# A change to a kernel

A Trainium2 kernel in raw Bass. Each change is traced through the code before it is run; then its result is given, and at the end why.

## The inputs

From the reference program:

~~~python
kernel_name = 'mk_sandwich_d1_jaxref_r8_333c8b'
~~~

The reference program's inputs, by name, type and shape:

~~~text
L0_attn_hidden_states: float32 [2, 1024, 512]
L0_attn_Wq: float32 [512, 4096]
L0_attn_Wk: float32 [512, 1024]
L0_attn_Wv: float32 [512, 1024]
L0_attn_Wo: float32 [4096, 512]
L0_ffn_w1: float32 [1376, 512]
L0_ffn_w2: float32 [1376, 512]
L0_ffn_w3: float32 [512, 1376]
~~~

## The kernel

This version passes the check below. Parts that the changes do not touch are left out, as marked.

~~~python
from contextlib import ExitStack
import numpy as np
import concourse.bass as bass
from concourse import mybir
F32 = mybir.dt.float32
F16 = mybir.dt.float16
BF16 = mybir.dt.bfloat16
ALU = mybir.AluOpType
ACT = mybir.ActivationFunctionType
AX = mybir.AxisListType
P = 128
HID = 512
NC = HID // P
HEADS, KVH = 32, 8
GRP = HEADS // KVH
BATCH, SEQ, WIN = 2, 1024, 64
TILES = BATCH * SEQ // P
TPB = SEQ // P
STEP = 4
TURNS = KVH * TILES
STEPS = TURNS // STEP
FFN = 1376
FC = (FFN + P - 1) // P
FLAST = FFN - (FC - 1) * P
QW = GRP * P
KVW = 2 * P
WW = QW + KVW + HID
WSCALE = 256.0
HSCALE = 16.0
ATT_SCALE = float(P) ** -0.5
EPS = 1e-5
MASKED = -1e30
BLK = 64
# ... lines 34 to 37 left out
CODE = np.array([-1.0, -0.6961928009986877, -0.5250730514526367, -0.39491748809814453,
# ... lines 39 to 41 left out
BOUND = ((CODE[:-1] + CODE[1:]) * np.float32(0.5)).astype(np.float32)
DELTA = (CODE[1:] - CODE[:-1]).astype(np.float32)
class Tile:
    def __init__(self, i, p):
        self.i, self.p = i, p
    def real(self):
        return not isinstance(self.i, int) or 0 <= STEP * self.i + self.p < TURNS
    def back(self, lag):
        q = self.p - lag
        return Tile(self.i + q // STEP, q % STEP) if q // STEP else Tile(self.i, q)
    def count(self):
        return self.i * STEP + (self.p + 1)
def wait_tile(eng, sem, t, back=0):
    v = t.count() - back
    if isinstance(v, int) and v <= 0:
        return
    eng.wait_ge(sem, v)
def turns(eng, last_lag, turn):
    for p in range(STEP):
        turn(Tile(0, p))
    with eng.Fori(1, STEPS) as i:
        for p in range(STEP):
            turn(Tile(i, p))
    for p in range(last_lag):
        turn(Tile(STEPS, p))
def layer(nc, x, wq, wk, wv, wo, wf, cosc, sinc, winmask, causal, cumsum, identc, keepc, dq, out):
# ... lines 68 to 77 left out
    with ExitStack() as whole:
        def sbw(name, shape, dt):
            return whole.enter_context(nc.sbuf_tensor(name, shape, dt))
        def sem(name):
            return whole.enter_context(nc.semaphore(name))
# ... lines 83 to 86 left out
        bank = [whole.enter_context(nc.psum_tensor(f"bank{j}", [P, 512], F32)) for j in range(8)]
# ... lines 88 to 94 left out
def attention(nc, sem, bank, rows, xh, xl, ident, stats, x_rows, wq_v, wk_v, wv_v, wo_v, wf_v, wf_p, dq_v, dq_p,
              cosc, sinc, winmask, causal, cumsum, identc, keepc):
    with ExitStack() as ctx:
        def sb(name, shape, dt=F32):
            return ctx.enter_context(nc.sbuf_tensor(name, shape, dt))
        xn = sb("xn", [P, STEP, HID])
        xshift = sb("xshift", [P, TILES])
        cos = sb("cos", [P, 2, STEP, P // 2])
        sin = sb("sin", [P, 2, STEP, 2, P // 2])
# ... lines 104 to 122 left out
        kc = sb("kc", [P, 2, P])
        ks = sb("ks", [P, 2, P])
        kabs = sb("kabs", [P, 2, P])
        kneg = sb("kneg", [P, 2, P])
        gh = sb("gh", [P, 2, P], F16)
        gl = sb("gl", [P, 2, P], F16)
        ke = sb("ke", [P, 2, P])
        ked = sb("ked", [P, 2, P])
        edT = sb("edT", [P, 2, 130])
        kt = sb("kt", [P, 2, P])
        ktT = sb("ktT", [P, 2, P])
        krT = sb("krT", [P, 4, WIN])
        va = sb("va", [P, 4, P])
        vm = sb("vm", [P, 4, P])
        sr = sb("sr", [P, 2, P])
        su = sb("su", [P, P])
        em = sb("em", [P, 2, 1])
        kmx = sb("kmx", [P, 2, 1])
        nkm = sb("nkm", [P, 2, 1])
        ksum = sb("ksum", [P, 2, 1])
        rks = sb("rks", [P, 2, 1])
        qmx = sb("qmx", [P, 2, GRP])
        nqm = sb("nqm", [P, 2, GRP])
        qsum = sb("qsum", [P, 2, GRP])
        rq = sb("rq", [P, 2, GRP])
        pmx = sb("pmx", [P, 2, GRP])
        npm = sb("npm", [P, 2, GRP])
        psm = sb("psm", [P, 2, GRP])
        rp = sb("rp", [P, 2, GRP])
        f_raw = sb("f_raw", [P, NF4_PIECE])
# ... lines 153 to 158 left out
        f_acc = sb("f_acc", [P, NF4_PIECE])
        f_dq = sb("f_dq", [P, NF4_PIECE])
        PQ, PKV, X0, X1, SC, SM, PO, PW = bank
        names = """q_done kv_done small_done qrT_done at_done sc_done pt_done u_done qsT_done ktT_done o_done
            wo_done v_ev ke_ev e1_ev l1_ev q_exp dec_ev krT_ev qrT_ev p_exp ktT_ev oT_ev
            kmx_d nkm_d kabs_ev kneg_d krope_d g_d gl_d rks_d kt_d qmx_d nqm_d qrope_d rq_d qt_d pmx_d npm_d
            rp_d am_d pa_d su_d em_d sr_d acc_d qrope_p krope_p qn_p pn_p
            wqk_sc wqk_hi wqk_lo wo_sc wo_hi wo_lo raw_a raw_b consts z_id
            x_st x_mv x_var x_sd x_rs x_shift x_norm x_turned x_hi x_lo zeroed id_in
# ... lines 168 to 170 left out
        def part_of(job, part):
            lo, hi = part_columns[part]
            src = raw_qkv[:, lo:hi] if part < 3 else raw_o[:]
            kind, n = ("wqk", job * 3 + (part + 1)) if part < 3 else ("wo", job + 1)
            return src, lo, hi, s[kind + "_sc"], s[kind + "_hi"], s[kind + "_lo"], n
# ... lines 176 to 182 left out
            def load_x(g):
                ts = slice(g * STEP, (g + 1) * STEP)
                sp.dma_start(rows[:, ts, :], x_rows[:, ts, :]).then_inc(x_in[g], 16)
            def load_weights(c, k, job):
                if not (isinstance(job, int) and job == 0):
                    sp.wait_ge(s["wqk_lo"], job * 3)
                sp.dma_start(raw_qkv[:, 0:QW], wq_v[c, k]).then_inc(s["raw_a"], 16)
                sp.dma_start(raw_qkv[:, QW:QW + P], wk_v[c, k]).then_inc(s["raw_a"], 16)
                sp.dma_start(raw_qkv[:, QW + P:], wv_v[c, k]).then_inc(s["raw_a"], 16)
                if not (isinstance(job, int) and job == 0):
                    sp.wait_ge(s["wo_lo"], job)
                sp.dma_start(raw_o[:], wo_v[c, k]).then_inc(s["raw_b"], 16)
            def load_piece(i, n):
                if not (isinstance(i, int) and i == 0):
                    sp.wait_ge(s["f_nrmd"], n)
                sp.dma_start(f_raw[:], wf_p[:, i, :]).then_inc(s["f_in"], 16)
            def store_piece(i):
                sp.wait_ge(s["f_dqd"], i + 1)
                sp.dma_start(dq_p[:, i, :], f_dq[:]).then_inc(s["f_out"], 16)
# ... lines 202 to 231 left out
        def _(pool):
            nc.gpsimd.memset(vm[:], 0.0).then_inc(s["z_id"], 1)
            def rotate_q(t):
                r = t.p % 2
                wait_tile(pool, s["qrope_d"], t)
                nc.gpsimd.tensor_tensor(qc[:, r, :], qc[:, r, :], qs[:, r, :], ALU.add).then_inc(s["qrope_p"], 1)
            def rotate_k(t):
                r = t.p % 2
                wait_tile(pool, s["krope_d"], t)
                nc.gpsimd.tensor_tensor(kc[:, r, :], kc[:, r, :], ks[:, r, :], ALU.add).then_inc(s["krope_p"], 1)
            def softmax_q(t):
                r = t.p % 2
                wait_tile(pool, s["rq_d"], t)
                v = qe[:, r, :].rearrange("p (h n) -> p h n", h=GRP)
                nc.gpsimd.tensor_tensor(v, v, rq[:, r, :].unsqueeze(2).to_broadcast([P, GRP, P]),
                                        ALU.mult).then_inc(s["qn_p"], 1)
            def softmax_p(t):
                r = t.p % 2
                wait_tile(pool, s["rp_d"], t)
                v = pr[:, r, :].rearrange("p (h n) -> p h n", h=GRP)
                nc.gpsimd.tensor_tensor(v, v, rp[:, r, :].unsqueeze(2).to_broadcast([P, GRP, P]),
                                        ALU.mult).then_inc(s["pn_p"], 1)
            def split_low(job, part):
                src, lo, hi, _, high, low, n = part_of(job, part)
                pool.wait_ge(high, n)
                nc.gpsimd.tensor_tensor(wl[:, job % 8, lo:hi], src, wh[:, job % 8, lo:hi], ALU.subtract).then_inc(low, 1)
            def nf4_add(t):
                for k in NF4_STEPS[t.p]:
                    pool.wait_ge(s["f_sd"], t.i * 15 + (k + 1))
                    if k == 1:
                        if not (isinstance(t.i, int) and t.i == 0):
                            pool.wait_ge(s["f_dqd"], t.i)
                        nc.gpsimd.tensor_tensor(f_acc[:], f_s[:, 0, :], f_s[:, 1, :], ALU.add).then_inc(s["f_ad"], 1)
                    elif k > 1:
                        pool.wait_ge(s["f_ad"], t.i * 14 + (k - 1))
                        nc.gpsimd.tensor_tensor(f_acc[:], f_acc[:], f_s[:, k % 8, :], ALU.add).then_inc(s["f_ad"], 1)
            def split_wo(job):
                src, lo, hi, scaled, high, _, n = part_of(job, 3)
                pool.wait_ge(s["raw_b"], (job + 1) * 16)
                nc.gpsimd.tensor_scalar(src, src, WSCALE, None, ALU.mult).then_inc(scaled, 1)
                pool.wait_ge(scaled, n)
                nc.gpsimd.tensor_copy(wh[:, job % 8, lo:hi], src).then_inc(high, 1)
                split_low(job, 3)
# ... lines 275 to 278 left out
            def clear(g):
                nc.gpsimd.memset(acc[:, g * STEP:(g + 1) * STEP, :], 0.0).then_inc(s["zeroed"], 1)
# ... lines 281 to 298 left out
        def _(act):
            def k_exps(t):
                r = t.p % 2
                wait_tile(act, s["kv_done"], t)
                wait_tile(act, s["krope_d"], t)
                wait_tile(act, s["o_done"], t, 3)
                nc.scalar.activation(va[:, t.p, :], PKV[:, P:2 * P], ACT.Copy, scale=0.5 / WSCALE)
                nc.scalar.activation(vm[0:WIN, t.p, :], PKV[0:WIN, P:2 * P], ACT.Copy, scale=0.5 / WSCALE)
                nc.scalar.activation(vm[WIN:P, (t.p + 1) % 4, :], PKV[WIN:P, P:2 * P], ACT.Copy, scale=0.5 / WSCALE)\
                    .then_inc(s["v_ev"], 1)
                wait_tile(act, s["nkm_d"], t)
                nc.scalar.activation(ke[:, r, :], PKV[:, 0:P], ACT.Exp, bias=nkm[:, r, :], scale=1.0 / WSCALE,
                                     accum_out=ksum[:, r, :]).then_inc(s["ke_ev"], 1)
                nc.scalar.activation(kabs[:, r, :], PKV[:, 0:P], ACT.Abs, scale=1.0 / WSCALE).then_inc(s["kabs_ev"], 1)
                wait_tile(act, s["kabs_ev"], t)
                nc.scalar.activation(kabs[:, r, :], kabs[:, r, :], ACT.Exp, scale=-1.0).then_inc(s["e1_ev"], 1)
                wait_tile(act, s["e1_ev"], t)
                nc.scalar.activation(kabs[:, r, :], kabs[:, r, :], ACT.Ln, bias=1.0).then_inc(s["l1_ev"], 1)
            def q_exps(t):
                r = t.p % 2
                wait_tile(act, s["qrope_d"], t)
                wait_tile(act, s["qsT_done"], t, 2)
                for h in range(GRP):
                    last = nc.scalar.activation(qe[:, r, h * P:(h + 1) * P], PQ[:, h * P:(h + 1) * P], ACT.Exp,
                                                bias=nqm[:, r, h:h + 1], scale=1.0 / WSCALE,
                                                accum_out=qsum[:, r, h:h + 1])
                last.then_inc(s["q_exp"], 1)
            def decays(t):
                r = t.p % 2
                wait_tile(act, s["small_done"], t)
                nc.scalar.activation(krT[:, 1 - r, :], SM[:, 260:260 + WIN], ACT.Copy)
                wait_tile(act, s["sc_done"], t, 1)
                nc.scalar.activation(krT[:, 2 + r, :], SM[:, 260 + WIN:260 + P], ACT.Copy).then_inc(s["krT_ev"], 1)
                nc.scalar.activation(ked[:, r, :], SM[:, 0:P], ACT.Exp, scale=-1.0)
                wait_tile(act, s["qt_d"], t, 2)
                wait_tile(act, s["sr_d"], t, 1)
                nc.scalar.activation(edT[:, r, :], SM[:, P:P + 130], ACT.Exp).then_inc(s["dec_ev"], 1)
            def copy_qrT(t):
                wait_tile(act, s["qrT_done"], t)
                wait_tile(act, s["sc_done"], t, 2)
                nc.scalar.activation(qrT[:, t.p % 2].rearrange("p b h n -> p h b n"),
                                     X0[:].rearrange("p (h b n) -> p h b n", h=GRP, b=2), ACT.Copy)\
                    .then_inc(s["qrT_ev"], 1)
            def p_exps(t):
                r = t.p % 2
                wait_tile(act, s["npm_d"], t)
                wait_tile(act, s["pt_done"], t, 2)
                for j in range(GRP):
                    last = nc.scalar.activation(pr[:, r, j * P:(j + 1) * P], SC[:, j * P:(j + 1) * P], ACT.Exp,
                                                bias=npm[:, r, j:j + 1], scale=ATT_SCALE,
                                                accum_out=psm[:, r, j:j + 1])
                last.then_inc(s["p_exp"], 1)
            def copy_ktT(t):
                wait_tile(act, s["ktT_done"], t)
                nc.scalar.activation(ktT[:, t.p % 2, :], SM[:, 0:P], ACT.Copy).then_inc(s["ktT_ev"], 1)
            def nf4_abs(t):
                i = t.i
                if t.p == 0:
                    act.wait_ge(s["f_in"], i * 16 + 16)
                    if isinstance(i, int) and i == 0:
                        act.wait_ge(s["f_rest"], 35)
                    else:
                        act.wait_ge(s["f_maxd"], i)
                    nc.scalar.activation(f_abs[:], f_raw[:], ACT.Abs).then_inc(s["f_absd"], 1)
            def split_high(i, job, part):
                src, lo, hi, scaled, high, _, n = part_of(job, part)
                if part == 0:
                    act.wait_ge(s["raw_a"], (job + 1) * 48)
                if part == 3:
                    act.wait_ge(s["raw_b"], (job + 1) * 16)
                nc.scalar.activation(src, src, ACT.Copy, scale=WSCALE).then_inc(scaled, 1)
                if not (isinstance(i, int) and i <= 0):
                    act.wait_ge(s["q_done"] if part < 3 else s["wo_done"], i * STEP)
                act.wait_ge(scaled, n)
                nc.scalar.activation(wh[:, job % 8, lo:hi], src, ACT.Copy).then_inc(high, 1)
            def copy_o(t):
                wait_tile(act, s["o_done"], t)
                wait_tile(act, s["wo_done"], t, 2)
                nc.scalar.activation(oT[:, t.p % 2].rearrange("p h b n -> p b h n"),
                                     PO[:].rearrange("p (b h n) -> p b h n", b=2, h=GRP), ACT.Copy)\
                    .then_inc(s["oT_ev"], 1)
            def turn(t):
# ... lines 381 to 383 left out
                if l1.real():
                    q_exps(l1)
                    decays(l1)
                if t.real():
                    k_exps(t)
                    nf4_abs(t)
                if l1.real():
                    copy_qrT(l1)
                    p_exps(l1)
                if t.real():
                    split_high(t.i, t.i + NC, t.p)
# ... lines 395 to 397 left out
            def x_deviation(g):
                ts = slice(g * STEP, (g + 1) * STEP)
                act.wait_ge(s["x_var"], g + 1)
                nc.scalar.activation(sd[:, ts], sd[:, ts], ACT.Sqrt).then_inc(s["x_sd"], 1)
            x_deviation(0)
            for g in range(TILES // STEP):
                ts = range(g * STEP, (g + 1) * STEP)
                act.wait_ge(s["x_shift"], g + 1)
                for t in ts:
                    if t >= STEP:
                        act.wait_ge(s["x_turned"], t - STEP + 1)
                    nc.scalar.activation(xn[:, t % STEP, :], rows[:, t, :], ACT.Identity, scale=rs[:, t:t + 1],
                                         bias=xshift[:, t:t + 1]).then_inc(s["x_norm"], 1)
                if g + 1 < TILES // STEP:
                    x_deviation(g + 1)
                for t in ts:
                    act.wait_ge(s["x_turned"], t + 1)
                    nc.scalar.activation(xh[:, :, t, :], x_bank[t % 4][:].rearrange("p (c n) -> p c n", c=NC),
                                         ACT.Copy).then_inc(s["x_hi"], 1)
                for part in range(3):
                    split_high(-1, g, part)
# ... lines 419 to 421 left out
        def _(dve):
            nc.vector.memset(sr[:], 0.0).then_inc(s["sr_d"], 1)
            cos_b = lambda t, n: cos[:, t.i % 2, t.p, :].unsqueeze(1).to_broadcast([P, n, P // 2])
            sin_b = lambda t, half, n: sin[:, t.i % 2, t.p, half, :].unsqueeze(1).to_broadcast([P, n, P // 2])
            def rope(t, src, n, dc, ds, done):
                s4 = src.rearrange("p (h a n) -> p h a n", h=n, a=2)
                d4 = ds.rearrange("p (h a n) -> p h a n", h=n, a=2)
                nc.vector.tensor_tensor(dc.rearrange("p (h n) -> p h n", n=P // 2),
                                        src.rearrange("p (h n) -> p h n", n=P // 2), cos_b(t, 2 * n), ALU.mult)
                nc.vector.tensor_tensor(d4[:, :, 0, :], s4[:, :, 1, :], sin_b(t, 0, n), ALU.mult)
                nc.vector.tensor_tensor(d4[:, :, 1, :], s4[:, :, 0, :], sin_b(t, 1, n), ALU.mult).then_inc(done, 1)
            def use_k(t):
                r = t.p % 2
                wait_tile(dve, s["kv_done"], t)
                nc.vector.tensor_reduce(kmx[:, r, :], PKV[:, 0:P], AX.X, ALU.max).then_inc(s["kmx_d"], 1)
                nc.vector.tensor_scalar(kneg[:, r, :], PKV[:, 0:P], 0.0, 1.0 / WSCALE, ALU.min, ALU.mult)\
                    .then_inc(s["kneg_d"], 1)
                wait_tile(dve, s["kmx_d"], t)
                nc.vector.tensor_scalar(nkm[:, r, :], kmx[:, r, :], -1.0 / WSCALE, None, ALU.mult).then_inc(s["nkm_d"], 1)
                wait_tile(dve, s["small_done"], t, 2)
                rope(t, PKV[:, 0:P], 1, kc[:, r, :], ks[:, r, :], s["krope_d"])
            def log_decay(t):
                r = t.p % 2
                wait_tile(dve, s["l1_ev"], t)
                wait_tile(dve, s["kneg_d"], t)
                wait_tile(dve, s["small_done"], t, 2)
                nc.vector.tensor_tensor(gh[:, r, :], kneg[:, r, :], kabs[:, r, :], ALU.subtract)
                nc.vector.tensor_tensor(kneg[:, r, :], kneg[:, r, :], kabs[:, r, :], ALU.subtract).then_inc(s["g_d"], 1)
            def low_decay(t):
                r = t.p % 2
                wait_tile(dve, s["g_d"], t)
                nc.vector.tensor_tensor(gl[:, r, :], kneg[:, r, :], gh[:, r, :], ALU.subtract).then_inc(s["gl_d"], 1)
            def use_q(t):
                r = t.p % 2
                wait_tile(dve, s["q_done"], t)
                nc.vector.tensor_reduce(qmx[:, r, :], PQ[:].rearrange("p (h n) -> p h n", h=GRP), AX.X, ALU.max)\
                    .then_inc(s["qmx_d"], 1)
                wait_tile(dve, s["qmx_d"], t)
                nc.vector.tensor_scalar(nqm[:, r, :], qmx[:, r, :], -1.0 / WSCALE, None, ALU.mult).then_inc(s["nqm_d"], 1)
                wait_tile(dve, s["qrT_done"], t, 2)
                rope(t, PQ[:], GRP, qc[:, r, :], qs[:, r, :], s["qrope_d"])
            def gla_k(t):
                r = t.p % 2
                wait_tile(dve, s["ke_ev"], t)
                nc.vector.reciprocal(rks[:, r, :], ksum[:, r, :]).then_inc(s["rks_d"], 1)
                wait_tile(dve, s["rks_d"], t)
                wait_tile(dve, s["dec_ev"], t)
                wait_tile(dve, s["u_done"], t, 2)
                nc.vector.scalar_tensor_tensor(out=kt[:, r, :], in0=ke[:, r, :], scalar=rks[:, r, :], in1=ked[:, r, :],
                                               op0=ALU.mult, op1=ALU.mult).then_inc(s["kt_d"], 1)
            def gla_q(t):
                r = t.p % 2
                wait_tile(dve, s["qsT_done"], t)
                wait_tile(dve, s["dec_ev"], t)
                wait_tile(dve, s["o_done"], t, 2)
                nc.vector.tensor_tensor(qtT[:, r].rearrange("p h b n -> p h (b n)"),
                                        X0[:].rearrange("p (h n) -> p h n", h=GRP),
                                        edT[:, r, 0:P].unsqueeze(1).to_broadcast([P, GRP, P]), ALU.mult)\
                    .then_inc(s["qt_d"], 1)
            def q_sums(t):
                r = t.p % 2
                wait_tile(dve, s["q_exp"], t)
                wait_tile(dve, s["qn_p"], t, 2)
                nc.vector.reciprocal(rq[:, r, :], qsum[:, r, :]).then_inc(s["rq_d"], 1)
            def p_max(t):
                r = t.p % 2
                wait_tile(dve, s["sc_done"], t)
                nc.vector.tensor_reduce(pmx[:, r, :], SC[:].rearrange("p (h n) -> p h n", h=GRP), AX.X, ALU.max)\
                    .then_inc(s["pmx_d"], 1)
                wait_tile(dve, s["pmx_d"], t)
                nc.vector.tensor_scalar(npm[:, r, :], pmx[:, r, :], -ATT_SCALE, None, ALU.mult).then_inc(s["npm_d"], 1)
            def p_sums(t):
                r = t.p % 2
                wait_tile(dve, s["p_exp"], t)
                wait_tile(dve, s["pn_p"], t, 2)
                nc.vector.reciprocal(rp[:, r, :], psm[:, r, :]).then_inc(s["rp_d"], 1)
            def mask_gla(t):
                wait_tile(dve, s["at_done"], t)
                wait_tile(dve, s["pa_d"], t, 1)
                nc.vector.tensor_tensor(am[:], X1[:], cau[:], ALU.mult).then_inc(s["am_d"], 1)
            def add_gla(t):
                wait_tile(dve, s["pt_done"], t)
                wait_tile(dve, s["am_d"], t)
                wait_tile(dve, s["o_done"], t, 2)
                nc.vector.tensor_tensor(pa[:, t.p % 2, :], X1[:], am[:], ALU.add).then_inc(s["pa_d"], 1)
            def state(t):
                r, nxt = t.p % 2, t.back(-1)
                wait_tile(dve, s["u_done"], t)
                nc.vector.tensor_tensor(su[:], SM[:, 0:P], sr[:, r, :], ALU.add).then_inc(s["su_d"], 1)
                if not nxt.real():
                    return
                wait_tile(dve, s["dec_ev"], nxt)
                scale = edT[:, 1 - r, P:P + 1]
                if nxt.p == 0:
                    nc.vector.tensor_tensor(em[:, 0, :], scale, keep[:, nxt.i % 2:nxt.i % 2 + 1] if isinstance(nxt.i, int)
                                            else keep[:].unsqueeze(2)[:, nxt.i % 2, :], ALU.mult).then_inc(s["em_d"], 1)
                    dve.wait_ge(s["em_d"], nxt.i)
                    scale = em[:, 0, :]
                wait_tile(dve, s["su_d"], t)
                nc.vector.tensor_scalar(sr[:, 1 - r, :], su[:], edT[:, r, P - 1:P], scale, ALU.mult, ALU.mult)\
                    .then_inc(s["sr_d"], 1)
            def add_out(t):
                if isinstance(t.i, int) and t.i == 0 and t.p == 0:
                    dve.wait_ge(s["zeroed"], TILES // STEP)
                wait_tile(dve, s["wo_done"], t)
                a = acc[:].rearrange("p (g q) n -> p g q n", q=STEP)[:, t_index(t), t.p, :]
                nc.vector.tensor_tensor(a, PW[:], a, ALU.add).then_inc(s["acc_d"], 1)
            def nf4_blocks(i):
                dve.wait_ge(s["f_absd"], i + 1)
                fmax = f_max[:, i % 2, :]
                nc.vector.tensor_reduce(fmax, f_abs[:].rearrange("p (b n) -> p b n", n=BLK), AX.X, ALU.max)\
                    .then_inc(s["f_maxd"], 1)
                dve.wait_ge(s["f_maxd"], i + 1)
                nc.vector.scalar_tensor_tensor(out=f_safe[:], in0=fmax, scalar=0.0, in1=fmax,
                                               op0=ALU.is_equal, op1=ALU.add).then_inc(s["f_safed"], 1)
                dve.wait_ge(s["f_safed"], i + 1)
                nc.vector.reciprocal(f_rec[:], f_safe[:]).then_inc(s["f_recd"], 1)
            def nf4(t):
# ... lines 540 to 548 left out
                for k in NF4_STEPS[t.p]:
                    if k >= 8:
                        dve.wait_ge(s["f_ad"], i * 14 + max(k - 8, 1))
                    elif not (isinstance(i, int) and i == 0):
                        dve.wait_ge(s["f_ad"], i * 14 - (6 - k if k < 7 else 0))
                    nc.vector.tensor_scalar(f_s[:, k % 8, :], f_nrm[:], float(BOUND[k]), float(DELTA[k]),
                                            ALU.is_gt, ALU.mult).then_inc(s["f_sd"], 1)
            def nf4_end(i):
                dve.wait_ge(s["f_ad"], i * 14 + 14)
                if isinstance(i, int) and i == 0:
                    dve.wait_ge(s["f_rout"], 16)
                else:
                    dve.wait_ge(s["f_out"], i * 16)
                nc.vector.scalar_tensor_tensor(
                    out=f_dq[:].rearrange("p (b n) -> p b n", n=BLK), in0=f_acc[:].rearrange("p (b n) -> p b n", n=BLK),
                    scalar=float(CODE[0]), in1=f_max[:, i % 2, :].unsqueeze(2).to_broadcast([P, NF4_PIECE // BLK, BLK]),
                    op0=ALU.add, op1=ALU.mult).then_inc(s["f_dqd"], 1)
            def turn(t):
                l1, l2, l3 = t.back(1), t.back(2), t.back(3)
# ... lines 568 to 606 left out
                def then(ins):
                    nonlocal done
                    done += 1
                    ins.then_inc(s["f_rest"], 1)
                    dve.wait_ge(s["f_rest"], done)
# ... lines 612 to 627 left out
            def x_statistics(g):
                st, mv, sd, _ = stats
                ts = range(g * STEP, (g + 1) * STEP)
                dve.wait_ge(x_in[g], 16)
                for t in ts:
                    nc.vector.bn_stats(st[:, t, :], rows[:, t, :]).then_inc(s["x_st"], 1)
                for t in ts:
                    dve.wait_ge(s["x_st"], t + 1)
                    nc.vector.bn_aggr(mv[:, t, :], st[:, t, :]).then_inc(s["x_mv"], 1)
                dve.wait_ge(s["x_mv"], (g + 1) * STEP)
                ts = slice(g * STEP, (g + 1) * STEP)
                nc.vector.tensor_scalar(sd[:, ts], mv[:, ts, 1], EPS, None, ALU.add).then_inc(s["x_var"], 1)
            def x_scales(g):
                _, mv, sd, rs = stats
                ts = slice(g * STEP, (g + 1) * STEP)
                dve.wait_ge(s["x_sd"], g + 1)
                nc.vector.reciprocal(rs[:, ts], sd[:, ts]).then_inc(s["x_rs"], 1)
                dve.wait_ge(s["x_rs"], g + 1)
                nc.vector.scalar_tensor_tensor(out=xshift[:, ts], in0=mv[:, ts, 0], scalar=-1.0, in1=rs[:, ts],
                                               op0=ALU.mult, op1=ALU.mult).then_inc(s["x_shift"], 1)
            def x_low(g):
                for t in range(g * STEP, (g + 1) * STEP):
                    dve.wait_ge(s["x_hi"], t + 1)
                    nc.vector.tensor_tensor(xl[:, :, t, :], x_bank[t % 4][:].rearrange("p (c n) -> p c n", c=NC),
                                            xh[:, :, t, :], ALU.subtract).then_inc(s["x_lo"], 1)
# ... lines 653 to 668 left out
        def _(pe):
# ... lines 670 to 682 left out
            def decays_and_krT(t):
                r = t.p % 2
                wait_tile(pe, s["gl_d"], t)
                wait_tile(pe, s["krope_p"], t)
                wait_tile(pe, s["ktT_ev"], t, 1)
                for g, start in ((gh, True), (gl, False)):
                    nc.tensor.matmul(SM[:, 0:P], cumh[:, 0:P], g[:, r, :], start=start, stop=not start)
                for g, start in ((gh, True), (gl, False)):
                    nc.tensor.matmul(SM[:, P:P + 130], g[:, r, :], cumh[:], start=start, stop=not start)
                nc.tensor.transpose(SM[:, 260:260 + P], kc[:, r, :], ident[:]).then_inc(s["small_done"], 1)
            def turn_q(t):
                r = t.p % 2
                wait_tile(pe, s["qrope_p"], t)
                wait_tile(pe, s["qt_d"], t, 1)
                for h in range(GRP):
                    last = nc.tensor.transpose(X0[:, h * P:(h + 1) * P], qc[:, r, h * P:(h + 1) * P], ident[:])
                last.then_inc(s["qrT_done"], 1)
            def gla_scores(t):
                r = t.p % 2
                wait_tile(pe, s["qt_d"], t)
                wait_tile(pe, s["ktT_ev"], t)
                wait_tile(pe, s["pa_d"], t, 1)
                nc.tensor.matmul(X1[:], ktT[:, r, :], qtT[:, r].rearrange("p h b n -> p b h n"),
                                 start=True, stop=True).then_inc(s["at_done"], 1)
            def project_out(t):
                if t.p == 0:
                    pe.wait_ge(s["wo_lo"], t.i + NC)
                wait_tile(pe, s["oT_ev"], t)
                wait_tile(pe, s["acc_d"], t, 1)
                sl = slot(t)
                for h in range(GRP):
                    for k, w in enumerate((wh, wl)):
                        last = nc.tensor.matmul(PW[:], oT[:, t.p % 2, h].rearrange("p b n -> p (b n)"),
                                                w[:, sl + h, QW + KVW:WW],
                                                start=(h == 0 and k == 0), stop=(h == GRP - 1 and k == 1))
                last.then_inc(s["wo_done"], 1)
            def project(t, dst, lo, hi, done):
                sl = slot(t)
                n = 0
                for c in range(NC):
                    for a, w in ((xh, wh), (xh, wl), (xl, wh)):
                        av = a[:].rearrange("p c (g q) n -> p c g q n", q=STEP)[:, c, t_index(t), t.p, :]
                        last = nc.tensor.matmul(dst, av, w[:, sl + c, lo:hi], start=(n == 0), stop=(n == 3 * NC - 1))
                        n += 1
                last.then_inc(done, 1)
            def project_q(t):
                wait_tile(pe, s["q_exp"], t, 1)
                project(t, PQ[:], 0, QW, s["q_done"])
            def project_kv(t):
                if t.p == 0:
                    pe.wait_ge(s["wqk_lo"], (t.i + NC) * 3)
                wait_tile(pe, s["kabs_ev"], t, 1)
                project(t, PKV[:, 0:KVW], QW, QW + KVW, s["kv_done"])
            def scores(t):
                r = t.p % 2
                wait_tile(pe, s["krT_ev"], t)
                wait_tile(pe, s["qrT_ev"], t)
                wait_tile(pe, s["p_exp"], t, 1)
                nc.tensor.matmul(SC[:], identb[:], win[:, 1, :] if t.p else win[:, t.i % 2, :], start=True, stop=False)
                low = 1 - r
                for b in range(2):
                    high = 2 + r if b else 3 - r
                    keys = krT[:, low:high + 1:high - low, :]
                    for hp in range(2):
                        j = 2 * b + hp
                        last = nc.tensor.matmul(SC[:, j * P:(j + 1) * P],
                                                qrT[:, r, b, 2 * hp:2 * hp + 2, :].rearrange("p h n -> p (h n)"), keys,
                                                start=False, stop=(j == 3))
                last.then_inc(s["sc_done"], 1)
            def probabilities(t):
                r = t.p % 2
                wait_tile(pe, s["pn_p"], t)
                wait_tile(pe, s["am_d"], t)
                for j in range(GRP):
                    last = nc.tensor.transpose(X1[:, j * P:(j + 1) * P], pr[:, r, j * P:(j + 1) * P], ident[:])
                last.then_inc(s["pt_done"], 1)
            def inter_and_update(t):
                r = t.p % 2
                wait_tile(pe, s["sr_d"], t)
                wait_tile(pe, s["oT_ev"], t, 1)
                nc.tensor.matmul(PO[:], sr[:, r, :], qtT[:, r].rearrange("p h b n -> p b h n"), start=True, stop=False)
                if t.back(-1).real():
                    wait_tile(pe, s["dec_ev"], t.back(-1))
                nc.tensor.matmul(SM[:, 0:P], kt[:, r, :], va[:, t.p, :], start=True, stop=True).then_inc(s["u_done"], 1)
            def qsT_and_ktT(t):
                r = t.p % 2
                wait_tile(pe, s["qn_p"], t)
                wait_tile(pe, s["qrT_ev"], t)
                for h in range(GRP):
                    last = nc.tensor.transpose(X0[:, h * P:(h + 1) * P], qe[:, r, h * P:(h + 1) * P], ident[:])
                last.then_inc(s["qsT_done"], 1)
                wait_tile(pe, s["kt_d"], t)
                wait_tile(pe, s["su_d"], t, 1)
                nc.tensor.transpose(SM[:, 0:P], kt[:, r, :], ident[:]).then_inc(s["ktT_done"], 1)
            def output(t):
                r = t.p % 2
                wait_tile(pe, s["pa_d"], t)
                wait_tile(pe, s["v_ev"], t)
                for b, v in enumerate((vm, va)):
                    last = nc.tensor.matmul(PO[:, b * 256:(b + 1) * 256], v[:, t.p, :], pa[:, r, b * 256:(b + 1) * 256],
                                            start=False, stop=(b == 1))
                last.then_inc(s["o_done"], 1)
# ... lines 785 to 808 left out
def ffn(nc, sem, bank, rows, xh, xl, ident, stats, x_rows, out_rows, dq):
    with ExitStack() as ctx:
        def sb(name, shape, dt=F32):
            return ctx.enter_context(nc.sbuf_tensor(name, shape, dt))
# ... lines 813 to 845 left out
        before = [("w12", j) for j in (0, shared, shared + 1)] + [("x", t) for t in range(STEP)]
        later = TILES // STEP - 1
        TURN_FROM = later + 1
# ... lines 849 to 876 left out
        def first(g):
            return isinstance(g, int) and g == 0
        with nc.Block() as block:
            def groups(eng, group):
                group(0)
                with eng.Fori(1, TILES // STEP) as g:
                    group(g)
            def rows_of(g, q):
                return rows[:].rearrange("p (g q) n -> p g q n", q=STEP)[:, g, q, :]
            def after(eng, sm, per, g, n):
                v = g * per + n
                if isinstance(v, int) and v <= 0:
                    return
                eng.wait_ge(sm, v)
            @block.sync
            def _(sp):
                def load_x(t):
                    if t >= 2 * STEP:
                        sp.wait_ge(r["x1"], t - 2 * STEP + 1)
                    sp.dma_start(xr[:, t % (2 * STEP), :], x_rows[:, t, :]).then_inc(x_in[t % (2 * STEP)], 16)
                def load_weights(n):
                    kind, j = jobs[n]
                    if n >= 4:
                        sp.wait_ge(r["turned"], place[jobs[n - 4]] + 1)
                    if kind == "w12":
                        m = min(P, 2 * FFN - j * P)
                        sp.dma_start(wt[0:m, n % 4, :], w12_v[j * P:j * P + m, :]).then_inc(w_in[n % 4], 16)
                    else:
                        m = width(j)
                        sp.dma_start(wt[:, n % 4, 0:m * HID // P].rearrange("p (j n) -> p j n", n=m),
                                     w3_v[:, :, j * P:j * P + m]).then_inc(w_in[n % 4], 16)
# ... lines 908 to 919 left out
                def group(g):
                    for q in range(STEP):
                        after(sp, f["oa"] if q % 2 else f["o"], STEP // 2, g, q // 2 + 1)
                        out4 = out_rows.rearrange("p (g q) n -> p g q n", q=STEP)
                        sp.dma_start(out4[:, g, q, :], yo[:, q, :]).then_inc(f_out[q], 16)
# ... lines 925 to 980 left out
                def group(g):
                    hidden(g, 0)
                    for c in range(1, FC):
                        hidden(g, c)
                        down(g, c - 1)
                    down(g, FC - 1)
# ... lines 987 to 991 left out
                def high(item):
                    act.wait_ge(r["turned"], place[item] + 1)
                    _, src, hi, _ = shown(item)
                    nc.scalar.activation(hi, src, ACT.Copy, scale=1.0 if item[0] == "x" else WSCALE)\
                        .then_inc(r["high"], 1)
                def deviation(kind, lo, hi):
                    sd = norms[kind][2][:, lo * STEP:hi * STEP]
                    act.wait_ge(r[kind + "_var"], hi)
                    nc.scalar.activation(sd, sd, ACT.Sqrt).then_inc(r[kind + "_sd"], 1)
                def normalise(kind, tiles):
                    act.wait_ge(r[kind + "_shift"], 2 if tiles[0] >= STEP else 1)
                    for t in tiles:
                        if kind == "new" and t >= STEP:
                            act.wait_ge(r["turned"], place[("x", t - STEP)] + 1)
                        nc.scalar.activation(xn[:, t % STEP, :] if kind == "new" else rows[:, t, :], rows[:, t, :],
                                             ACT.Identity, scale=norms[kind][3][:, t:t + 1],
                                             bias=shift[kind][:, t:t + 1]).then_inc(r["xn" if kind == "new" else "z"], 1)
# ... lines 1009 to 1048 left out
            def _(dve):
                def low(item):
                    dve.wait_ge(r["high"], place[item] + 1)
                    _, src, hi, lo = shown(item)
                    if item[0] == "x":
                        nc.vector.tensor_tensor(lo, src, hi, ALU.subtract).then_inc(r["low"], 1)
                    else:
                        nc.vector.scalar_tensor_tensor(out=lo, in0=src, scalar=WSCALE, in1=hi,
                                                       op0=ALU.mult, op1=ALU.subtract).then_inc(r["low"], 1)
# ... lines 1058 to 1071 left out
                def scales(kind, lo, hi):
                    _, mv, sd, rs = norms[kind]
                    ts = slice(lo * STEP, hi * STEP)
                    n = 2 if lo else 1
                    dve.wait_ge(r[kind + "_sd"], n)
                    nc.vector.reciprocal(rs[:, ts], sd[:, ts]).then_inc(r[kind + "_rs"], 1)
                    dve.wait_ge(r[kind + "_rs"], n)
                    nc.vector.scalar_tensor_tensor(out=shift[kind][:, ts], in0=mv[:, ts, 0], scalar=-1.0, in1=rs[:, ts],
                                                   op0=ALU.mult, op1=ALU.mult).then_inc(r[kind + "_shift"], 1)
                def group(g):
# ... lines 1082 to 1113 left out
                    nc.vector.scalar_tensor_tensor(out=ysh[:, :], in0=ymv[:, :, 0], scalar=-1.0, in1=yrs[:, :],
                                                   op0=ALU.mult, op1=ALU.mult).then_inc(f["shift"], 1)
                    for n, q in enumerate(range(0, STEP, 2)):
                        after(dve, f_out[q], 16, g, 0)
                        nc.vector.tensor_scalar(yo[:, q, :], Y[q][:], ymv[:, q, 0:1], yrs[:, q:q + 1],
                                                ALU.subtract, ALU.mult).then_inc(f["z"], 1)
                    for n, q in enumerate(range(0, STEP, 2)):
                        after(dve, f["z"], STEP // 2, g, n + 1)
                        nc.vector.tensor_tensor(yo[:, q, :], yo[:, q, :], rows_of(g, q), ALU.add).then_inc(f["o"], 1)
                statistics("att", 0)
                scales("att", 0, 1)
# ... lines 1125 to 1136 left out
            def _(pool):
                def residual(g):
                    for t in range(g * STEP, (g + 1) * STEP):
                        pool.wait_ge(x_in[t % (2 * STEP)], 16 * (t // (2 * STEP) + 1))
                        pool.wait_ge(r["z"], t + 1)
                        nc.gpsimd.tensor_tensor(rows[:, t, :], rows[:, t, :], xr[:, t % (2 * STEP), :], ALU.add)\
                            .then_inc(r["x1"], 1)
                def group(g):
# ... lines 1145 to 1152 left out
                    for n, q in enumerate(range(1, STEP, 2)):
                        after(pool, f["za"], STEP // 2, g, n + 1)
                        nc.gpsimd.tensor_tensor(yo[:, q, :], yo[:, q, :], rows_of(g, q), ALU.add).then_inc(f["oa"], 1)
                residual(0)
                groups(pool, group)
def constants():
    half = np.arange(P // 2, dtype=np.float32)
    inv = (np.float32(1.0) / np.power(np.float32(10000.0), np.float32(2.0) * half / np.float32(P))).astype(np.float32)
    fr = np.arange(SEQ, dtype=np.float32)[:, None] * inv[None, :]
    lay = lambda a: np.ascontiguousarray(a.reshape(TPB, P, P // 2).transpose(1, 0, 2).reshape(P, 2, STEP, P // 2))
    cos = lay(np.cos(fr).astype(np.float32) / np.float32(WSCALE))
    sn = lay(np.sin(fr).astype(np.float32) / np.float32(WSCALE))
    sin = np.ascontiguousarray(np.stack([-sn, sn], axis=3))
    a = np.arange(P)[:, None] % WIN
    slot = np.arange(P)[None, :]
# ... lines 1168 to 1190 left out
def kernel(L0_attn_hidden_states, L0_attn_Wq, L0_attn_Wk, L0_attn_Wv, L0_attn_Wo, L0_ffn_w1, L0_ffn_w2, L0_ffn_w3):
# ... lines 1192 to 1200 left out
    args = [nc.dram_tensor(k, v.shape, mybir.dt.from_np(v.dtype), kind="ExternalInput").ap() for k, v in arrays.items()]
    dq = nc.dram_tensor("dequantised", (3 * FFN * HID,), F32, kind="Internal").ap()
    out = nc.dram_tensor("out", (BATCH, SEQ, HID), F32, kind="ExternalOutput").ap()
# ... lines 1204 to 1206 left out
~~~

## The check

Each version is built for the chip and then run in the instruction-level simulator with its race detector on. The run must end, and the outputs must be finite and agree with the reference within bounds. A version can fail by a data race, a semaphore race, a deadlock, NaN or inf, wrong values, a read of memory that it has not written, or a refusal by the build. The simulator fills memory that was never written with NaN and refuses most reads of bytes that still belong to an earlier tile.

## Change 1, to the kernel above

~~~diff
--- before.py
+++ after.py
@@ -123,11 +123,9 @@
         kc = sb("kc", [P, 2, P])
         ks = sb("ks", [P, 2, P])
         kabs = sb("kabs", [P, 2, P])
-        kneg = sb("kneg", [P, 2, P])
         gh = sb("gh", [P, 2, P], F16)
         gl = sb("gl", [P, 2, P], F16)
         ke = sb("ke", [P, 2, P])
-        ked = sb("ked", [P, 2, P])
         edT = sb("edT", [P, 2, 130])
         kt = sb("kt", [P, 2, P])
         ktT = sb("ktT", [P, 2, P])
@@ -135,17 +133,14 @@
         va = sb("va", [P, 4, P])
         vm = sb("vm", [P, 4, P])
         sr = sb("sr", [P, 2, P])
-        su = sb("su", [P, P])
         em = sb("em", [P, 2, 1])
         kmx = sb("kmx", [P, 2, 1])
         nkm = sb("nkm", [P, 2, 1])
         ksum = sb("ksum", [P, 2, 1])
         rks = sb("rks", [P, 2, 1])
-        qmx = sb("qmx", [P, 2, GRP])
         nqm = sb("nqm", [P, 2, GRP])
         qsum = sb("qsum", [P, 2, GRP])
         rq = sb("rq", [P, 2, GRP])
-        pmx = sb("pmx", [P, 2, GRP])
         npm = sb("npm", [P, 2, GRP])
         psm = sb("psm", [P, 2, GRP])
         rp = sb("rp", [P, 2, GRP])
@@ -159,6 +154,11 @@
         f_acc = sb("f_acc", [P, NF4_PIECE])
         f_dq = sb("f_dq", [P, NF4_PIECE])
         PQ, PKV, X0, X1, SC, SM, PO, PW = bank
+        kneg = PKV[:, 2 * P:3 * P]
+        ked = PKV[:, 3 * P:4 * P]
+        su = SM[:, 0:P]
+        qmx = SM[:, 388:388 + GRP]
+        pmx = SM[:, 392:392 + GRP]
         names = """q_done kv_done small_done qrT_done at_done sc_done pt_done u_done qsT_done ktT_done o_done
             wo_done v_ev ke_ev e1_ev l1_ev q_exp dec_ev krT_ev qrT_ev p_exp ktT_ev oT_ev
             kmx_d nkm_d kabs_ev kneg_d krope_d g_d gl_d rks_d kt_d qmx_d nqm_d qrope_d rq_d qt_d pmx_d npm_d
@@ -329,7 +329,8 @@
                 nc.scalar.activation(krT[:, 1 - r, :], SM[:, 260:260 + WIN], ACT.Copy)
                 wait_tile(act, s["sc_done"], t, 1)
                 nc.scalar.activation(krT[:, 2 + r, :], SM[:, 260 + WIN:260 + P], ACT.Copy).then_inc(s["krT_ev"], 1)
-                nc.scalar.activation(ked[:, r, :], SM[:, 0:P], ACT.Exp, scale=-1.0)
+                wait_tile(act, s["kt_d"], t, 1)
+                nc.scalar.activation(ked, SM[:, 0:P], ACT.Exp, scale=-1.0)
                 wait_tile(act, s["qt_d"], t, 2)
                 wait_tile(act, s["sr_d"], t, 1)
                 nc.scalar.activation(edT[:, r, :], SM[:, P:P + 130], ACT.Exp).then_inc(s["dec_ev"], 1)
@@ -384,11 +385,11 @@
                 if l1.real():
                     q_exps(l1)
                     decays(l1)
+                    copy_qrT(l1)
                 if t.real():
                     k_exps(t)
                     nf4_abs(t)
                 if l1.real():
-                    copy_qrT(l1)
                     p_exps(l1)
                 if t.real():
                     split_high(t.i, t.i + NC, t.p)
@@ -434,7 +435,7 @@
                 r = t.p % 2
                 wait_tile(dve, s["kv_done"], t)
                 nc.vector.tensor_reduce(kmx[:, r, :], PKV[:, 0:P], AX.X, ALU.max).then_inc(s["kmx_d"], 1)
-                nc.vector.tensor_scalar(kneg[:, r, :], PKV[:, 0:P], 0.0, 1.0 / WSCALE, ALU.min, ALU.mult)\
+                nc.vector.tensor_scalar(kneg, PKV[:, 0:P], 0.0, 1.0 / WSCALE, ALU.min, ALU.mult)\
                     .then_inc(s["kneg_d"], 1)
                 wait_tile(dve, s["kmx_d"], t)
                 nc.vector.tensor_scalar(nkm[:, r, :], kmx[:, r, :], -1.0 / WSCALE, None, ALU.mult).then_inc(s["nkm_d"], 1)
@@ -445,19 +446,19 @@
                 wait_tile(dve, s["l1_ev"], t)
                 wait_tile(dve, s["kneg_d"], t)
                 wait_tile(dve, s["small_done"], t, 2)
-                nc.vector.tensor_tensor(gh[:, r, :], kneg[:, r, :], kabs[:, r, :], ALU.subtract)
-                nc.vector.tensor_tensor(kneg[:, r, :], kneg[:, r, :], kabs[:, r, :], ALU.subtract).then_inc(s["g_d"], 1)
+                nc.vector.tensor_tensor(gh[:, r, :], kneg, kabs[:, r, :], ALU.subtract)
+                nc.vector.tensor_tensor(kneg, kneg, kabs[:, r, :], ALU.subtract).then_inc(s["g_d"], 1)
             def low_decay(t):
                 r = t.p % 2
                 wait_tile(dve, s["g_d"], t)
-                nc.vector.tensor_tensor(gl[:, r, :], kneg[:, r, :], gh[:, r, :], ALU.subtract).then_inc(s["gl_d"], 1)
+                nc.vector.tensor_tensor(gl[:, r, :], kneg, gh[:, r, :], ALU.subtract).then_inc(s["gl_d"], 1)
             def use_q(t):
                 r = t.p % 2
                 wait_tile(dve, s["q_done"], t)
-                nc.vector.tensor_reduce(qmx[:, r, :], PQ[:].rearrange("p (h n) -> p h n", h=GRP), AX.X, ALU.max)\
+                nc.vector.tensor_reduce(qmx, PQ[:].rearrange("p (h n) -> p h n", h=GRP), AX.X, ALU.max)\
                     .then_inc(s["qmx_d"], 1)
                 wait_tile(dve, s["qmx_d"], t)
-                nc.vector.tensor_scalar(nqm[:, r, :], qmx[:, r, :], -1.0 / WSCALE, None, ALU.mult).then_inc(s["nqm_d"], 1)
+                nc.vector.tensor_scalar(nqm[:, r, :], qmx, -1.0 / WSCALE, None, ALU.mult).then_inc(s["nqm_d"], 1)
                 wait_tile(dve, s["qrT_done"], t, 2)
                 rope(t, PQ[:], GRP, qc[:, r, :], qs[:, r, :], s["qrope_d"])
             def gla_k(t):
@@ -467,7 +468,7 @@
                 wait_tile(dve, s["rks_d"], t)
                 wait_tile(dve, s["dec_ev"], t)
                 wait_tile(dve, s["u_done"], t, 2)
-                nc.vector.scalar_tensor_tensor(out=kt[:, r, :], in0=ke[:, r, :], scalar=rks[:, r, :], in1=ked[:, r, :],
+                nc.vector.scalar_tensor_tensor(out=kt[:, r, :], in0=ke[:, r, :], scalar=rks[:, r, :], in1=ked,
                                                op0=ALU.mult, op1=ALU.mult).then_inc(s["kt_d"], 1)
             def gla_q(t):
                 r = t.p % 2
@@ -486,10 +487,10 @@
             def p_max(t):
                 r = t.p % 2
                 wait_tile(dve, s["sc_done"], t)
-                nc.vector.tensor_reduce(pmx[:, r, :], SC[:].rearrange("p (h n) -> p h n", h=GRP), AX.X, ALU.max)\
+                nc.vector.tensor_reduce(pmx, SC[:].rearrange("p (h n) -> p h n", h=GRP), AX.X, ALU.max)\
                     .then_inc(s["pmx_d"], 1)
                 wait_tile(dve, s["pmx_d"], t)
-                nc.vector.tensor_scalar(npm[:, r, :], pmx[:, r, :], -ATT_SCALE, None, ALU.mult).then_inc(s["npm_d"], 1)
+                nc.vector.tensor_scalar(npm[:, r, :], pmx, -ATT_SCALE, None, ALU.mult).then_inc(s["npm_d"], 1)
             def p_sums(t):
                 r = t.p % 2
                 wait_tile(dve, s["p_exp"], t)
@@ -507,7 +508,7 @@
             def state(t):
                 r, nxt = t.p % 2, t.back(-1)
                 wait_tile(dve, s["u_done"], t)
-                nc.vector.tensor_tensor(su[:], SM[:, 0:P], sr[:, r, :], ALU.add).then_inc(s["su_d"], 1)
+                nc.vector.tensor_tensor(su, SM[:, 0:P], sr[:, r, :], ALU.add).then_inc(s["su_d"], 1)
                 if not nxt.real():
                     return
                 wait_tile(dve, s["dec_ev"], nxt)
@@ -518,7 +519,7 @@
                     dve.wait_ge(s["em_d"], nxt.i)
                     scale = em[:, 0, :]
                 wait_tile(dve, s["su_d"], t)
-                nc.vector.tensor_scalar(sr[:, 1 - r, :], su[:], edT[:, r, P - 1:P], scale, ALU.mult, ALU.mult)\
+                nc.vector.tensor_scalar(sr[:, 1 - r, :], su, edT[:, r, P - 1:P], scale, ALU.mult, ALU.mult)\
                     .then_inc(s["sr_d"], 1)
             def add_out(t):
                 if isinstance(t.i, int) and t.i == 0 and t.p == 0:
@@ -772,7 +773,7 @@
                     last = nc.tensor.transpose(X0[:, h * P:(h + 1) * P], qe[:, r, h * P:(h + 1) * P], ident[:])
                 last.then_inc(s["qsT_done"], 1)
                 wait_tile(pe, s["kt_d"], t)
-                wait_tile(pe, s["su_d"], t, 1)
+                wait_tile(pe, s["sr_d"], t)
                 nc.tensor.transpose(SM[:, 0:P], kt[:, r, :], ident[:]).then_inc(s["ktT_done"], 1)
             def output(t):
                 r = t.p % 2
~~~

### Trace

1. The diff, hunk by hunk.
- SBUF tensors `kneg`, `ked` (two slots each), `su`, `qmx` and `pmx` are removed.
- New views: `kneg = PKV[:, 256:384]`, `ked = PKV[:, 384:512]`, `su = SM[:, 0:128]`, `qmx = SM[:, 388:392]`, `pmx = SM[:, 392:396]`, all with one slot.
- `decays`: new wait `kt_d` with lag 1; the Exp now writes `ked` in PKV.
- ACT `turn`: `copy_qrT(l1)` moves in front of `k_exps(t)`.
- `use_k`, `log_decay`, `low_decay`, `use_q`, `gla_k`, `p_max` and `state` use the new views.
- `qsT_and_ktT`: wait `su_d` lag 1 becomes `sr_d` lag 0.

2. Space and overlap. A bank is `[P, 512]` F32. `project_kv` writes `PKV[:, 0:KVW]`, columns 0 to 255, so 256:512 is free in bytes. SM holds 0:128, 128:258 and 260:388, so 388:396 is free in bytes. No new range passes 512, and SBUF only shrinks.

3. Operand legality. `log_decay` has `kneg` in PSUM and `kabs` in SBUF: one PSUM tensor input. `low_decay` pairs `kneg` with SBUF `gh`. `gla_k` has `ke` in SBUF and `ked` in PSUM. `state` has SM and SBUF `sr`, then `su` with SBUF scalars. Every new PSUM write is F32, by VectorE or ScalarE. GpSimd touches none of the five. Nothing for a build refusal here.

4. `su` in place. `state(t)` adds into `SM[:, 0:P]`, increments `su_d`, waits for it, then reads it to write `sr`. The next PE writer of those columns is the ktT transpose of t+1. `sr_d` is 1 from the memset, and `state(t)` raises it to t+2. `qsT_and_ktT(t+1)` waits for t+2. For t=0 that is 2, after the read of `su`. For the last turn, 127, it waits for 128, given by `state(126)`, whose successor is real. The replaced wait closes this hazard. It also needs nothing later from another engine than the old one except `dec_ev(t+1)`, already awaited before the u matmul.

5. `ked` with one slot. `decays(t)` waits `kt_d >= t`, so `gla_k(t-1)` has read it; at t=0 the value is 0 and the wait is skipped. `gla_k(t)` waits `dec_ev(t)`, incremented by the Exp after the `ked` write on the same in-order engine. The bytes themselves are handed over correctly.

6. `kneg` with one slot. `use_k(t+1)` must be issued after `low_decay(t)` on DVE. The DVE `turn` is partly left out, so this cannot be settled. An order with `low_decay(t)` first is safe for the bytes if DVE also waits on `gl_d(t)` or on a later DVE increment, or drains, before `use_k(t+1)`.

7. SM as a shared bank: `pmx`. `scores(l1)` waits `qrT_ev(l1)`. `copy_qrT(l1)` still stands after `decays(l1)` on ACT, so the SM reads of `decays` end before `sc_done(l1)` and before `p_max(l1)`. Against the PE's ktT transpose, the order of `p_max` relative to `gla_k` and `state` matters; those lines are left out. `qmx` is in the same position: `q_exps(l1)` waits `qrope_d(l1)` before `decays(l1)`, which orders the `decays(l1)` accesses on ACT, while `decays_and_krT(l1)` on PE waits `gl_d`, `krope_p` and `ktT_ev`, none of which names `qmx`.

8. PKV as a shared bank. The Trainium skill's PSUM page says that two engines on one bank and quadrant at once collide even at disjoint columns, and asks for guards by bank. The earlier guards had this form: `k_exps` waits `krope_d` before reading PKV, and `project_kv(t)` waits `kabs_ev(t-1)`, once the last PKV read of t-1. Which PKV accesses now come later than `kabs_ev(t-1)`? Three do: `log_decay`/`low_decay(t-1)`, after `l1_ev(t-1)`; the `ked` write in `decays(t-1)`, after `small_done(t-1)`; the `ked` read in `gla_k(t-1)`, after `dec_ev(t-1)`. The wait in `project_kv` is unchanged.

9. Can PE order hide this? The PE `turn` is not printed, and no hunk touches it. One fact follows from the passing code: `copy_qrT(l1)` used to follow `k_exps(t)`, which waits `kv_done(t)`; `qsT_and_ktT(l1)` waits `qrT_ev(l1)`. So `project_kv(t)` must be issued before `qsT_and_ktT(l1)`, or the old kernel would hang. That function holds the only direct PE wait on `kt_d(l1)`.

10. Case A: PE issues `project_kv(t)` before `decays_and_krT(l1)`. With t=1 it starts once `kabs_ev` is 1. ACT then runs Exp and Ln, raises `l1_ev` to 1, and DVE writes `kneg` in the PKV bank while the 12 matmuls of `project_kv(1)` may still write columns 0:256. The direct waits do not order the two.

11. Case B: PE issues it after `decays_and_krT(l1)`. Then `small_done(l1)` releases ACT to write `ked` in PKV while PE may be in `project_kv(t)`. Only an `inter_and_update(l2)` between them, with its wait on `dec_ev(l1)`, orders that write. Even so, `gla_k(l1)` reads `ked` after `dec_ev(l1)`, and `kt_d(l1)` is awaited too late by step 9. An indirect wait on a later DVE result could cover it.

12. A third placement: `gla_k(l1)` after `use_k(t)` on DVE. Then `kv_done(t)` orders it behind PE, but `k_exps(t)` needs only `krope_d(t)` and `nkm_d(t)` and reads PKV on ACT beside DVE's `ked` read. The page counts reads against reads as a collision too.

13. Deadlock by the moved `copy_qrT(l1)`: it needs `qrT_done(l1)` and `sc_done(l3)`. `turn_q(l1)` needs `qrope_p(l1)` and `qt_d(l2)`. If PE issues `turn_q(l1)` after something that waits for a result of `k_exps(t)`, a cycle would form. `project_kv(t)` waits only `kabs_ev(l1)`, already past. The printed functions show no cycle.

14. Weighing. Bytes and counts are handed over well, and `su` is closed by `sr_d`. The weak place is PKV: it gained late DVE and ACT users, and its PE writer kept the old `kabs_ev` wait. The placements in steps 10 to 12 each leave a pair unordered by direct waits; unseen turn order could cover some of them indirectly. The forecast is a PSUM bank conflict between `project_kv(t)` and the `kneg` or `ked` accesses of t-1, with SM's `qmx` and `pmx` as second candidates.

Verdict before the run: it fails with a data race (chance of passing: 30 in 100).

### Result

The version failed with a data race.

~~~text
PsumBankConflict: PSUM bank conflict (core 0): DVE READ(bank1) and the earlier PE WRITE(bank1) both use PSUM bank 1, partitions 0-31, and nothing orders them: the earlier instruction is PE instruction #100 and engine DVE is only synchronized with PE instructions through #76.
Prior Instruction I-2228 :  PE Matmult out=[dt.float32@bank1_set:[[512, 128], [1, 256]]] in=[dt.float16@wh_set+4352:[[10240, 128], [1, 256]], dt.float16@xl_set+6272:[[8192, 128], [1, 128]]] start_tensor_calc=False stop_tensor_calc=True tile_size=(128, 128) tile_position=(0, 0)  update:S[s_kv_done]++1
Current Instruction I-1387 : DVE TensorTensor wait:S[s_kneg_d]>=1 out=[dt.float16@gh_set:[[256, 128], [1, 128]]] in=[dt.float32@bank1_set+256:[[512, 128], [1, 128]], dt.float32@kabs_set:[[256, 128], [1, 128]]] op=AluOpType.subtract 
~~~

## Trying a fix

Steps 8 and 10 found this. PE #100 is the last matmul of `project_kv(1)`: `xl_set+6272` is chunk 3, tile 1, and `wh_set+4352` is slot 3, column `QW`. I-1387 is `log_decay(0)`, reading `kneg` in bank1. `ked` repeats the slip; step 7's `qmx` and `pmx` do likewise in SM.

~~~diff
--- before.py
+++ after.py
@@ -155,9 +155,9 @@
         f_dq = sb("f_dq", [P, NF4_PIECE])
         PQ, PKV, X0, X1, SC, SM, PO, PW = bank
-        kneg = PKV[:, 2 * P:3 * P]
-        ked = PKV[:, 3 * P:4 * P]
+        kneg = sb("kneg", [P, P])[:]
+        ked = sb("ked", [P, P])[:]
         su = SM[:, 0:P]
-        qmx = SM[:, 388:388 + GRP]
-        pmx = SM[:, 392:392 + GRP]
+        qmx = sb("qmx", [P, GRP])[:]
+        pmx = sb("pmx", [P, GRP])[:]
         names = """q_done kv_done small_done qrT_done at_done sc_done pt_done u_done qsT_done ktT_done o_done
             wo_done v_ev ke_ev e1_ev l1_ev q_exp dec_ev krT_ev qrT_ev p_exp ktT_ev oT_ev
~~~

The four scratch values leave the shared PSUM banks but keep the single slot of the change, and `su` stays in SM behind `sr_d`, so SBUF still shrinks. `ked` is handed over by `dec_ev` and `kt_d`; the other three are used by DVE alone, which waits on `kneg_d`, `g_d`, `qmx_d` and `pmx_d` before it reads the results, and on later DVE increments before it writes the slots anew in the next turn. `small_done` already follows `kt_d` of the turn before, so that new wait should not block. The left risks are the moved `copy_qrT`, and a DVE order in which `use_k` overtakes `low_decay`, which the message makes unlikely. Chance of passing: 85 in 100.

The patched version passed the check.

The pass confirms that taking `kneg` out of bank1 ends the reported conflict. It cures the fault and adds no waits, and the version was not run on a chip. The price is four of the five PSUM placements. They return to SBUF with one slot each: 1,056 of the 2,624 bytes per partition that the change freed. The report shows a conflict for `kneg` alone, so the try says more than is shown where it has `ked`, `qmx` and `pmx` repeat the slip. Moving those three leans on left-out turn order, and no run tested those moves alone.

## Why change 1 failed

The deciding rule is in the Trainium skill's PSUM page: two engines' accesses to one bank and quadrant must be ordered, even at disjoint columns. Before the change `kneg` lay in SBUF, so `kabs_ev` could be the bank's last guard. Where the two accesses overlap on a chip, the page gives `PSUM_COLLISION`, status 1004, and mostly wrong data for the read.

The trace in hindsight. The forecast was right. Steps 8 and 10 decided it. Step 13 is inexact: it says that `project_kv(t)` waits only `kabs_ev(l1)`, but at `t.p == 0` it also waits for `wqk_lo`; the fault does not rest on it. Step 12's "needs only" leaves out the waits of `k_exps(t)` on `kv_done(t)` and on `o_done` with lag 3; in the placement it describes, neither makes ACT wait for `gla_k(l1)`. Steps 8 and 10 name the pair's turn and functions; the access reported is the read of `kneg` just before the write that step 10 names.

The result settles Case A: under Case B, `gl_d` in `decays_and_krT(0)` would have put `log_decay(0)` before `project_kv(1)`. That shows the start of the loop only. Steps 6, 7, 11 and 12 lean on left-out turn order.

The doubts about `ked`, `qmx` and `pmx` were not run: the patched version has all three in SBUF, so its pass does not say whether their places in PKV and SM would have failed. It does run `su` in SM behind `sr_d`, the single slots and the moved `copy_qrT`, and no fault came from them.

To carry over. When an SBUF temporary moves into unused columns of a PSUM bank, check that each of its reads and writes is ordered, directly or through other waits, against every other engine's accesses to the same bank and quadrant, before it and after it. A guard that names the bank's earlier last reader may no longer name the last one.
